# Hybrid convolution, channel attention, causal attention and gated expert block per image

A Trainium2 kernel in raw Bass, and a series of changes to it. Each change is traced through the code, then its result is given.

The kernel loops over B images and takes each through convolution heads with channel attention, a normalisation, causal attention with 6 heads, and gated experts. PE multiplies into eight PSUM banks, ACT and DVE drain the banks and split values into high and low parts, Pool computes reciprocal roots and pads the image, and SP issues most loads and stores. Attention has two passes: pass 1 computes scores in 72 pieces to find row maxima, and the 36 entries of STEPS compute exponentials and weighted values, with the last 42 pieces scheduled among them. Buffers lie at fixed offsets and several share bytes, so the order comes from named semaphores, which a producer raises and a consumer waits for with `wait_ge`. The slots of pass 1 take their banks from the table SLOT_BANK, which PE, DVE and ACT all use.

## The inputs

The reference program's inputs, by name, type and shape:

~~~text
x: float32 [16, 192, 32, 32]
L0_conv_ln_g: float32 [192, 32, 32]
L0_conv_ln_b: float32 [192, 32, 32]
L0_conv_wq_p: float32 [8, 24, 24]
L0_conv_bq_p: float32 [8, 24]
L0_conv_wq_d: float32 [192, 1, 3, 3]
L0_conv_bq_d: float32 [192]
L0_conv_wk_p: float32 [8, 24, 24]
L0_conv_bk_p: float32 [8, 24]
L0_conv_wk_d: float32 [192, 1, 3, 3]
L0_conv_bk_d: float32 [192]
L0_conv_wv_p: float32 [8, 24, 24]
L0_conv_bv_p: float32 [8, 24]
L0_conv_wv_d: float32 [192, 1, 3, 3]
L0_conv_bv_d: float32 [192]
L0_conv_alpha: float32 [8]
L0_conv_w_f: float32 [192, 192]
L0_conv_b_f: float32 [192]
L1_attn_W_qkv: float32 [576, 192]
L1_attn_W_proj: float32 [192, 192]
L1_attn_b_proj: float32 [192]
L1_ffn_gate_w: float32 [192, 4]
L1_ffn_gate_b: float32 [4]
L1_ffn_w1: float32 [4, 192, 768]
L1_ffn_b1: float32 [4, 768]
L1_ffn_w2: float32 [4, 768, 192]
L1_ffn_b2: float32 [4, 192]
~~~

## The kernel

This version passes the check below. Parts that the changes do not touch are left out, as marked.

~~~python
from contextlib import ExitStack
import concourse.bass as bass
from concourse import mybir
F32 = mybir.dt.float32
F32R = mybir.dt.float32r
BF16 = mybir.dt.bfloat16
ALU = mybir.AluOpType
ACT = mybir.ActivationFunctionType
AX = mybir.AxisListType.X
NEG = -3.0e38
P = 128
BANK = 512
def hybrid_block_kernel(nc, x, ln_g, ln_b, conv_w, conv_bias_row, conv_taps, conv_bias, alpha_rows, w_f_t, b_f,
                        w_qkv_a, w_qkv_b, w_proj, w_proj_t, b_proj, gate_w_a, gate_w_b, gate_b, w1_a, w1_b, b1_t,
                        w2, b2, out):
    B, C, SH, SW = x.shape
    N = SH * SW
    NC = N // P
    HALF = C // 2
    NH, HC = conv_w.shape[1], conv_w.shape[0]
    HPH = NH // 2
    CM = conv_w.shape[2]
    PW = SW + 2
    XP = 1160
    SL = SH * PW
    TAPS = [3 * dy + dx for dy in range(3) for dx in range(3)]
    SHIFT = [PW * dy + dx for dy in range(3) for dx in range(3)]
    STACKS = [TAPS[:5], TAPS[5:]]
    KROWS = [(HC + 1) * len(s) for s in STACKS]
    H, D = 6, C // 6
    GROUPS = [[0, 1], [2, 3], [4, 5]]
    SCALE = float(D) ** -0.5
    E = gate_w_a.shape[1]
    HID = w1_a.shape[1] // E
    J = HID // P
    CB = C - P
    QC = N // BANK
    TPC = BANK // P
    NT = QC * E * J
    assert (N, C, CB, QC, HC * NH) == (1024, 192, 64, 2, C) and KROWS[0] <= P
    scratch = nc.dram_tensor("padded_scratch", [C, XP], F32, kind="Internal").ap()
    inside_taps = nc.dram_tensor("inside_taps", [len(TAPS), SL], F32, kind="Internal").ap()
    mask_scratch = nc.dram_tensor("inside_scratch", [XP], F32, kind="Internal").ap()
    with ExitStack() as ctx:
        base = (nc.sbuf_base + 31) // 32 * 32
        place = [0]
        def at(name, shape, dt, offset):
            return nc.alloc_sbuf_tensor_at(name, shape, dt, offset=base + offset)
        def size(shape, dt):
            n = 1
            for s in shape[1:]:
                n *= s
            return (n * (2 if dt == BF16 else 4) + 31) // 32 * 32
        def sb(name, shape, dt=F32):
            t = at(name, shape, dt, place[0])
            place[0] += size(shape, dt)
            return t
        def sb_split(name, shape):
            hi = sb(name + "_hi", shape, F32R)
            src = at(name + "_src", shape, F32, place[0])
            lo = sb(name + "_lo", shape, F32R)
            return hi, lo, src
# ... lines 63 to 112 left out
        R_T = place[0]
# ... lines 114 to 120 left out
        R = place[0]
        K = 1024
        ring = [[at(f"ring{s}_{k}", [P, 2, SL], F32, R + s * 17408 + k * 8704) for k in range(2)] for s in range(2)]
        xhat = at("xhat", [P, NC, 2 * P], F32, R)
        QS = at("QS", [P, H, N], F32R, R)
        KS = at("KS", [P, H, N], F32R, R + 24 * K)
# ... lines 127 to 136 left out
        PT = at("PT", [P, 8, BANK], F32, R + 56 * K)
# ... lines 138 to 152 left out
        ctx.enter_context(nc.sbuf_tensor("whole_map", [P, (R + 75 * K) // 4], F32))
        ps = ctx.enter_context(nc.psum_tensor("ps", [P, 8 * BANK], F32))
        def bank(b, n=1):
            return ps[:, b * BANK:(b + n) * BANK]
        names = []
        def sem(name):
            s = ctx.enter_context(nc.semaphore(name))
            names.append(s)
            return s
# ... lines 162 to 166 left out
        conv_sb, e_sb, mix_sb, T_hi, qk_hi, v_done, mrow_sb, p_sb, unscaled_sb, grow_sb, gexp_sb, gelu_sb, out_sb = map(
            sem, "conv_sb e_sb mix_sb T_hi qk_hi v_done mrow_sb p_sb unscaled_sb grow_sb gexp_sb gelu_sb out_sb".split())
        chain, qkT_sb, lm_sb, attn_sb, attnT_sb, y_sb, veps, xhat_sb, T_lo, qk_lo, mx_sb, mneg_sb, at_sb, o_sb = map(
            sem, "chain qkT_sb lm_sb attn_sb attnT_sb y_sb veps xhat_sb T_lo qk_lo mx_sb mneg_sb at_sb o_sb".split())
        gsub, lo_sb, t_acc, acc_sb, xstat, img_veps, xg_sb, xn_sb = map(
            sem, "gsub lo_sb t_acc acc_sb xstat img_veps xg_sb xn_sb".split())
        rstd_sb, tb_sb, ks_ones, img_rstd, pad_zero, padded = map(sem, "rstd_sb tb_sb ks_ones img_rstd pad_zero padded".split())
        ring_ld = [sem(f"ring_ld{p}") for p in range(4)]
        v_dma = [sem(f"v_dma{p}") for p in range(2)]
        stack_ld = [sem(f"stack_ld{n}") for n in range(3)]
        STACK_LOADS = [16 * 6, 16 * 6, 16 * 12]
        m_ld = [sem(f"m_ld{g}") for g in range(len(GROUPS))]
        b2_ld, x_ld, g_ld, b_ld, scr_w = map(sem, "b2_ld x_ld g_ld b_ld scr_w".split())
        started = sem("started")
# ... lines 181 to 186 left out
        RING = 16 * (len(TAPS) + len(STACKS))
        block = ctx.enter_context(nc.Block())
        def load_ring(sp, p):
            for s, taps in enumerate(STACKS):
                dst = ring[p % 2][s]
                for j, tap in enumerate(taps):
                    src = scratch[2 * p * HC:2 * (p + 1) * HC, SHIFT[tap]:SHIFT[tap] + SL]
                    sp.dma_start(dst[HC * j:HC * (j + 1), :, :],
                                 src.rearrange("(h c) l -> c h l", c=HC)).then_inc(ring_ld[p], 16)
                nt = len(taps)
                sp.dma_start(dst[HC * nt:HC * nt + nt, :, :],
                             inside_taps[taps[0]:taps[0] + nt, :].unsqueeze(1).to_broadcast([nt, 2, SL])
                             ).then_inc(ring_ld[p], 16)
        def load_image(sp, i):
            sp.dma_start(x_sb[:, :, :], x[i].rearrange("(h p) a b -> p h (a b)", h=2)).then_inc(x_ld, 16)
            sp.dma_start(gb_sb[:, :, :], ln_g.rearrange("(h p) a b -> p h (a b)", h=2)).then_inc(g_ld, 16)
        def load_shift(sp):
            sp.wait_ge(xg_sb, 2)
            sp.dma_start(gb_sb[:, :, :], ln_b.rearrange("(h p) a b -> p h (a b)", h=2)).then_inc(b_ld, 16)
        def store_padded(sp):
            sp.wait_ge(padded, 2)
            sp.dma_start(scratch.rearrange("(h p) l -> p h l", h=2), xpad[:, :, :]).then_inc(scr_w, 16)
            sp.wait_ge(scr_w, 16)
        def chained(dve):
            count = [0]
            def link(ins):
                count[0] += 1
                ins.then_inc(chain, 1)
                dve.wait_ge(chain, count[0])
            return link
        def image_norm_steps(dve, link):
            v = nc.vector
            def stats(q):
                if q == 0:
                    dve.wait_ge(x_ld, 16)
                ins = v.bn_stats(pstat[:, q, :], x_sb[:, q // 2, BANK * (q % 2):BANK * (q % 2 + 1)])
                if q == 3:
                    link(ins)
            def partition_mean():
                v.bn_aggr(pmv[:, :], pstat[:, :, :]).then_inc(xstat, 1)
            def deviation():
                dve.wait_ge(xstat, 1)
                dve.wait_ge(stat_ps, 1)
                link(v.tensor_copy(img[:, 0:1], bank(stat_bank)[0:HALF, 0:1]))
                link(v.tensor_tensor(img[:, 1:2], pmv[:, 0:1], img[:, 0:1], ALU.subtract))
                link(v.tensor_tensor(img[:, 2:3], img[:, 1:2], img[:, 1:2], ALU.mult))
                v.tensor_tensor(img[:, 3:4], img[:, 2:3], pmv[:, 1:2], ALU.add).then_inc(xstat, 1)
            def variance():
                dve.wait_ge(stat_ps, 2)
                v.tensor_scalar(img[:, 4:5], bank(stat_bank)[0:HALF, 1:2], 1e-5, None, ALU.add).then_inc(img_veps, 1)
            def gain(h):
                if h == 0:
                    dve.wait_ge(g_ld, 16)
                v.scalar_tensor_tensor(out=x_sb[:, h, :], in0=x_sb[:, h, :], scalar=img[:, 0:1],
                                       in1=gb_sb[:, h, :], op0=ALU.subtract, op1=ALU.mult).then_inc(xg_sb, 1)
            def shift(h):
                if h == 0:
                    dve.wait_ge(b_ld, 16)
                    dve.wait_ge(img_rstd, 1)
                    dve.wait_ge(xg_sb, 2)
                v.scalar_tensor_tensor(out=xn[:, h, :], in0=x_sb[:, h, :], scalar=img[:, 5:6], in1=gb_sb[:, h, :],
                                       op0=ALU.mult, op1=ALU.add).then_inc(xn_sb, 1)
            return stats, partition_mean, deviation, variance, gain, shift
        def start_image(eng, i):
            eng.wait_ge(next_image, i + 1)
            eng.sem_inc(started, 1)
        def average_mean(pe):
            pe.wait_ge(xstat, 1)
            nc.tensor.matmul(bank(stat_bank)[0:HALF, 0:1], ones_avg[:, :], pmv[:, 0:1], start=True, stop=True).then_inc(stat_ps, 1)
        def average_var(pe):
            pe.wait_ge(xstat, 2)
            nc.tensor.matmul(bank(stat_bank)[0:HALF, 1:2], ones_avg[:, :], img[:, 3:4], start=True, stop=True).then_inc(stat_ps, 1)
        def image_rstd(pool):
            pool.wait_ge(img_veps, 1)
            nc.gpsimd.tensor_tensor(img[:, 5:6], img[:, 4:5], minus_half[0:HALF, 0:1], ALU.pow).then_inc(img_rstd, 1)
        def pad_image(pool):
            pool.wait_ge(xn_sb, 2)
            nc.gpsimd.memset(xpad[:, :, :], 0.0).then_inc(pad_zero, 1)
            pool.wait_ge(pad_zero, 1)
            for h in range(2):
                inner = xpad[:, h, 0:PW * (SH + 2)].rearrange("p (a b) -> p a b", b=PW)[:, 1:SH + 1, 1:SW + 1]
                nc.gpsimd.tensor_copy(inner, xn[:, h, :].rearrange("p (a b) -> p a b", b=SW)).then_inc(padded, 1)
        STEPS = [(g, c, kb) for g in range(len(GROUPS)) for c in range(QC) for kb in range(TPC * (c + 1))]
        def half_done(g, c):
            return max(s for s, (gg, cc, _) in enumerate(STEPS) if (gg, cc) == (g, c)) + 1
        def query_range(c, kb):
            off = P * (kb - TPC * c) if kb >= TPC * c else 0
            return off, BANK - off
        PIECES = [(h, qc, k0, min(BANK, P * (qc + 1) - k0))
                  for h in range(H) for qc in range(NC) for k0 in range(0, P * (qc + 1), BANK)]
        PG = len(PIECES) // len(GROUPS)
        SG = len(STEPS) // len(GROUPS)
        LEAD = 6
        PIECES_PER_STEP = 2
        def pass1_schedule():
            before_steps = [("scores", n) for n in range(PG + LEAD)]
            before_steps[PG + 2:PG + 2] = [("maxima", 0, half) for half in range(QC)]
            n, g, at_step = PG + LEAD, 1, []
            for _ in STEPS:
                uses = []
                if g < len(GROUPS) and n >= PG * (g + 1):
                    uses += [("maxima", g, half) for half in range(QC)]
                    g += 1
                more = min(PIECES_PER_STEP, len(PIECES) - n)
                uses += [("scores", n + m) for m in range(more)]
                n += more
                at_step.append(uses)
            return before_steps, at_step
        PASS1_BEFORE, PASS1_AT = pass1_schedule()
        SLOTS = PASS1_BEFORE + [use for uses in PASS1_AT for use in uses]
        SLOT_BANK = {use: n % 4 if n < len(PASS1_BEFORE) else n % 2 for n, use in enumerate(SLOTS)}
        QK_ORDER = [(0, 0), (1, 0), (0, 1), (2, 0), (1, 1), (2, 1)]
        V_FIRST = 6
        QK_FIRST = 2
        LAST_GROUP = len(GROUPS) - 1
        AT_GROUP = QC * LAST_GROUP
        OUT_STEP = SG * LAST_GROUP + 9
        def out_bank(k):
            return k % 2 if k < TPC else 6 + k % 2
        OUT0 = 31
        STAT = 13
        BIAS0 = 8
        def acc_bank(idx, tt):
            return 2 + (TPC * idx + tt) % 6
        stat_use = (STAT // J + 1, 0)
        stat_bank = acc_bank(*stat_use)
        out_use = [(OUT0 // J + 1, 0), (OUT0 // J + 1, 1), (QC * E, 0), (QC * E, 1)]
        T_ORDER = []
        for n in range(NT + 2):
            if n >= J and n % J < 2:
                T_ORDER += [("sum", n // J - 1, 2 * (n % J) + tt, part) for part in (0, 1) for tt in (0, 1)]
            if BIAS0 <= n < BIAS0 + NC * E:
                T_ORDER.append(("bias", n - BIAS0))
        def t_count(*op):
            return T_ORDER.index(op) + 1
        @block.sync
        def _(sp):
# ... lines 324 to 345 left out
            for s, taps in enumerate(STACKS):
                nt = len(taps)
                for j, tap in enumerate(taps):
                    sp.dma_start(wconv[s][HC * j:HC * (j + 1), :, :], conv_w).then_inc(w_ld["conv"], 16)
                    sp.dma_start(wtap[s][HC * j:HC * (j + 1), :, :],
# ... lines 351 to 374 left out
            sp.sem_inc(next_image, 1)
            with sp.Fori(0, B) as i:
                for h in range(NH):
                    if h in (2, 4):
                        p = 2 + (h - 2) // 2
                        sp.wait_ge(conv_ps, h)
                        load_ring(sp, p)
                    sp.wait_ge(conv_sb, h + 1)
                    if h == NH - 1:
                        sp.wait_ge(dram_written, i * (32 * QC) + 16 * len(TAPS))
                    sp.dma_start(vp[HC * (h % HPH):HC * (h % HPH + 1), h // HPH, :],
                                 qkve[h % 2][64:64 + HC, :]).then_inc(v_dma[h % 2], 16)
                def load_queries(j, first, end, signal):
                    for r, part in enumerate((QKh, QKl, QKh)):
                        sp.dma_start(QS[D * r:D * (r + 1), 2 * first + j:2 * end:2, :].bitcast(F32),
                                      part[D * j:D * (j + 1), first:end, :].bitcast(F32)).then_inc(signal, 16)
                def load_keys(j, first, end, signal):
                    for r, part in enumerate((QKh, QKh, QKl)):
                        sp.dma_start(KS[D * r:D * (r + 1), 2 * first + j:2 * end:2, :].bitcast(F32),
                                      part[64 + D * j:64 + D * (j + 1), first:end, :].bitcast(F32)).then_inc(signal, 16)
                def load_maxima(g):
                    sp.wait_ge(mrow_sb, QC * (g + 1))
                    for j, h in enumerate(GROUPS[g]):
                        sp.dma_start(QS[96:98, h, :].bitcast(F32), mrow[g][2 * j:2 * j + 2, :].bitcast(F32)
                                     ).then_inc(m_ld[g], 16)
                sp.wait_ge(qk_lo, QK_ORDER.index((0, 1)) + 1)
                for j in range(2):
                    load_queries(j, 0, 1, stack_ld[j])
                    load_keys(j, 0, 1, stack_ld[j])
                sp.wait_ge(qk_lo, 2 * len(GROUPS))
                for j in range(2):
                    load_queries(j, 1, len(GROUPS), stack_ld[2])
                    load_keys(j, 1, len(GROUPS), stack_ld[2])
                load_maxima(0)
                load_maxima(1)
                load_maxima(2)
                sp.wait_ge(o_ps, NC)
                load_image(sp, (i + 1) % B)
                sp.dma_start(b2_bc[:, :, :], b2.partition_broadcast(P)).then_inc(b2_ld, 16)
                load_shift(sp)
                store_padded(sp)
                sp.wait_ge(lnT_ps, 8)
                for p in range(2):
                    sp.wait_ge(ring_ld[p + 2], RING)
                    load_ring(sp, p)
                def store_output(c):
                    o_img = out[i].rearrange("c a b -> c (a b)")
                    sp.dma_start(o_img[0:P, BANK * c:BANK * (c + 1)], outs_a[:, c, :]).then_inc(dram_written, 16)
                    sp.dma_start(o_img[P:C, BANK * c:BANK * (c + 1)], outs_b[:, c, :]).then_inc(dram_written, 16)
# ... lines 424 to 432 left out
                store_output(1)
            sp.wait_ge(dram_written, B * 32 * QC + 16 * len(TAPS))
        @block.gpsimd
        def _(pool):
# ... lines 437 to 474 left out
            with pool.Fori(0, B) as i:
                start_image(pool, i)
                def token_rstd(count):
                    pool.wait_ge(veps, count)
                    ch = slice(TPC * ((count - 1) % 2), TPC * ((count - 1) % 2 + 1))
                    g.tensor_tensor(rstd[:, 1, ch], rstd[:, 0, ch], minus_half[:, 0:TPC], ALU.pow).then_inc(rstd_sb, 1)
# ... lines 481 to 485 left out
                pool.wait_ge(tb_sb, 1)
                g.memset(KS[96:98, :, :].bitcast(F32), 1.0).then_inc(ks_ones, 1)
                token_rstd(3)
                token_rstd(4)
# ... lines 490 to 492 left out
        def _(dve):
# ... lines 494 to 535 left out
            with dve.Fori(0, B) as i:
# ... lines 537 to 539 left out
                def conv_qk(h):
                    dve.wait_ge(qkT_ps, h + 1)
                    src = bank(4 + h % 2).rearrange("p (k j c) -> p k j c", j=2, c=32)[:, :, :, 0:HC]
                    v.tensor_copy(qkt[:, :, :, HC * h:HC * (h + 1)], src).then_inc(qkT_sb, 1)
                def channel_logits(f):
                    dve.wait_ge(logit_ps, f + 1)
                    link(v.scalar_tensor_tensor(out=lm[:, f, :], in0=bank(6 + f)[0:HALF, 0:HALF],
                                                scalar=ralpha[:, f:f + 1], in1=block_mask[:, :],
                                                op0=ALU.mult, op1=ALU.add))
                    v.tensor_reduce(sm[:, f:f + 1], lm[:, f, :], AX, ALU.max, negate=True).then_inc(lm_sb, 1)
                def channel_attention(f):
                    dve.wait_ge(e_sb, f + 1)
                    link(v.reciprocal(sm[:, 4 + f:5 + f], sm[:, 2 + f:3 + f]))
                    v.tensor_scalar(lm[:, f, :], lm[:, f, :], sm[:, 4 + f:5 + f], None, ALU.mult).then_inc(attn_sb, 1)
                    dve.wait_ge(attnT_ps, f + 1)
                    v.tensor_copy(attn_t[:, f, :], bank(6 + f)[0:HALF, P:P + HALF]).then_inc(attnT_sb, 1)
# ... lines 556 to 563 left out
                def token_stats(k, done, count):
                    dve.wait_ge(done, count)
                    ins = v.bn_stats(tstat[:, k, :], t_sb[:, k, :])
                    if k % TPC:
                        v.bn_aggr(tmv[:, k - 1, :], tstat[:, k - 1, :])
                    link(ins)
                    if k % TPC == TPC - 1:
                        link(v.bn_aggr(tmv[:, k, :], tstat[:, k, :]))
                        ch = slice(k - TPC + 1, k + 1)
                        v.tensor_scalar(rstd[:, 0, ch], tmv[:, ch, 1], 1e-5, None, ALU.add).then_inc(veps, 1)
                def normed(a, j):
                    dve.wait_ge(rstd_sb, 2 * a + j + 1)
                    for k in range(TPC * j, TPC * (j + 1)):
                        v.tensor_scalar(xhat[:, k, 0:C], t_sb[:, k, :], tmv[:, k, 0:1], rstd[:, 1, k:k + 1],
                                        ALU.subtract, ALU.mult)
                        v.tensor_scalar(xhat[:, k, C:2 * P], t_sb[:, k, P:C], tmv[:, k, 0:1], rstd[:, 1, k:k + 1],
                                        ALU.subtract, ALU.mult).then_inc(xhat_sb, 1)
                def low_channels(a, j):
                    cols = slice(BANK * j, BANK * (j + 1))
                    dve.wait_ge(T_hi, 4 * a + 2 * j + 1)
                    v.tensor_tensor(T2[:, cols], bank(4 + 2 * j), T0[:, cols].bitcast(F32), ALU.subtract
                                    ).then_inc(T_lo, 1)
                    dve.wait_ge(T_hi, 4 * a + 2 * j + 2)
                    v.tensor_tensor(T1[64:P, cols], bank(5 + 2 * j)[64:P, :], T1[64:P, cols].bitcast(F32),
                                    ALU.subtract).then_inc(T_lo, 1)
                def low_qk(n):
                    f, nh = QK_ORDER[n]
                    dve.wait_ge(qk_hi, n + 1)
                    v.tensor_tensor(QKl[:, f, BANK * nh:BANK * (nh + 1)], bank(n % 4),
                                    QKh[:, f, BANK * nh:BANK * (nh + 1)].bitcast(F32), ALU.subtract).then_inc(qk_lo, 1)
                def channel_mixed(k):
                    dve.wait_ge(y_ps, k + 1)
                    v.tensor_tensor(t_sb[:, k, :], bank(k % 4)[:, 0:C], bf_bc[:, :], ALU.add).then_inc(y_sb, 1)
                for k in range(NC):
                    channel_mixed(k)
                    if k:
                        token_stats(k - 1, y_sb, k)
                    if k == TPC + 2:
                        normed(0, 0)
                token_stats(NC - 1, y_sb, NC)
                low_channels(0, 0)
                normed(0, 1)
                for n in range(QK_FIRST):
                    low_qk(n)
                low_channels(0, 1)
                for n in range(QK_FIRST, 6):
                    low_qk(n)
                def score_max(n):
                    h, qc, k0, keys = PIECES[n]
                    dve.wait_ge(s_ps, n + 1)
                    dst = mx if k0 == 0 else mx_far
                    v.tensor_reduce(dst[:, qc, h:h + 1], bank(SLOT_BANK["scores", n])[:, 0:keys], AX, ALU.max
                                    ).then_inc(mx_sb, 1)
                def minus_max(g):
                    dve.wait_ge(mx_sb, PG * (g + 1))
                    hs = slice(2 * g, 2 * g + 2)
                    link(v.tensor_tensor(mx[:, TPC:NC, hs], mx[:, TPC:NC, hs], mx_far[:, TPC:NC, hs], ALU.max))
                    src = mx[:, :, hs]
                    link(v.tensor_scalar(mneg[g][:, :, :, 0], src, -1.0, None, ALU.mult))
                    v.scalar_tensor_tensor(out=mneg[g][:, :, :, 1], in0=src, scalar=-1.0,
                                           in1=mneg[g][:, :, :, 0].bitcast(F32),
                                           op0=ALU.mult, op1=ALU.subtract).then_inc(mneg_sb, 1)
                def maxima_of(uses):
                    for use in uses:
                        if use[0] == "scores":
                            score_max(use[1])
                            if (use[1] + 1) % PG == 0:
                                minus_max(use[1] // PG)
                def quarter(n):
                    return slice(BANK // 4 * n, BANK // 4 * (n + 1))
                def reciprocals(g, n):
                    dve.wait_ge(unscaled_sb, QC * (g + 1))
                    link(v.reciprocal(sums[g][:, quarter(n)], sums[g][:, quarter(n)]))
                def scaled(g, c):
                    half = slice(64 * c, 64 * (c + 1))
                    v.tensor_tensor(aTa[64 * g:64 * (g + 1), BANK * c:BANK * (c + 1)], unscaled[g][half, :],
                                    sums[g][half, :], ALU.mult).then_inc(at_sb, 1)
                def last_scaled(c, n):
                    g = LAST_GROUP
                    dve.wait_ge(p_used, half_done(g, c))
                    dve.wait_ge(at_sb, AT_GROUP + TPC * c)
                    link(v.reciprocal(sums[0][0:64, quarter(n)], bank(6 + c)[64:P, quarter(n)]))
                    v.tensor_tensor(aTb[:, BANK * c + P * n:BANK * c + P * (n + 1)], bank(6 + c)[0:64, quarter(n)],
                                    sums[0][0:64, quarter(n)], ALU.mult).then_inc(at_sb, 1)
                maxima_of(PASS1_BEFORE)
                for s, (g, c, kb) in enumerate(STEPS):
                    sg = s % SG
# ... lines 651 to 657 left out
                def attended(k):
                    dve.wait_ge(o_ps, k + 1)
                    v.tensor_tensor(t_sb[:, k, :], bank(out_bank(k))[:, 0:C], t_sb[:, k, :], ALU.add).then_inc(o_sb, 1)
# ... lines 661 to 672 left out
                def attended_pair(k):
                    for kk in (k, k + 1):
                        attended(kk)
                    for kk in (k, k + 1):
                        token_stats(kk, o_sb, kk + 1)
                def onto_tokens(op, k, ins):
                    at = T_ORDER.index(op)
                    before_it = [n for n in range(at) if chunk_of(T_ORDER[n]) == k]
                    if before_it:
                        dve.wait_ge(t_acc, before_it[-1] + 1)
                    ins().then_inc(t_acc, 1)
                def chunk_of(op):
                    return op[1] // E if op[0] == "bias" else TPC * (op[1] // E) + op[2]
# ... lines 686 to 717 left out
                def low_part(n):
                    dve.wait_ge(gelu_sb, n + 1)
                    v.tensor_tensor(g_lo[:, n % 2, :], g32[:, n % 2, :], g_hi[:, n % 2, :].bitcast(F32),
                                    ALU.subtract).then_inc(lo_sb, 1)
# ... lines 722 to 764 left out
        def _(act):
            a = nc.scalar
            act.sem_inc(setup_ready, 1)
            with act.Fori(0, B) as i:
                start_image(act, i)
                def conv_out(h):
                    act.wait_ge(conv_ps, h + 1)
                    if h >= 2:
                        act.wait_ge(qkT_ps, h - 1)
                        act.wait_ge(v_dma[h % 2], 16 * (h // 2))
                    a.activation(qkve[h % 2][:, :], bank(2 * (h % 2), 2)[0:CM, :], ACT.Identity,
                                 bias=convb[:, h:h + 1]).then_inc(conv_sb, 1)
                def channel_exp(f):
                    act.wait_ge(lm_sb, f + 1)
                    a.activation(lm[:, f, :], lm[:, f, :], ACT.Exp, bias=sm[:, f:f + 1],
                                 accum_out=sm[:, 2 + f:3 + f]).then_inc(e_sb, 1)
                def mixing(f):
                    act.wait_ge(mix_ps, f + 1)
                    a.activation(mix[:, f, :], bank(6 + f)[0:HALF, 2 * P:2 * P + C], ACT.Copy).then_inc(mix_sb, 1)
                for h in range(NH):
# ... lines 785 to 789 left out
                mixing(1)
                def high_channels(norm, j):
                    for b, dst in ((4 + 2 * j, T0), (5 + 2 * j, T1)):
                        act.wait_ge(lnT_ps, 4 * norm + b - 3)
                        a.activation(dst[:, BANK * j:BANK * (j + 1)], bank(b), ACT.Copy).then_inc(T_hi, 1)
                def values_out(k):
                    act.wait_ge(v_ps, k + 1)
                    a.activation(v_sb[:, k, :], bank(4 + k % 4)[:, 0:C], ACT.Copy).then_inc(v_done, 1)
                def maxima_row(g, half):
                    act.wait_ge(mT_ps, QC * g + half + 1)
                    a.activation(mrow[g][:, BANK * half:BANK * (half + 1)],
                                 bank(SLOT_BANK["maxima", g, half])[0:2 * len(GROUPS[g]), :], ACT.Copy
                                 ).then_inc(mrow_sb, 1)
                def half_out(g, c):
                    act.wait_ge(p_used, half_done(g, c))
                    half = slice(64 * c, 64 * (c + 1))
                    a.activation(unscaled[g][half, :], bank(6 + c)[0:64, :], ACT.Copy)
                    a.activation(sums[g][half, :], bank(6 + c)[64:P, :], ACT.Copy).then_inc(unscaled_sb, 1)
                high_channels(0, 0)
                for n in range(6):
                    if n == QK_FIRST:
                        high_channels(0, 1)
                    f, nh = QK_ORDER[n]
                    act.wait_ge(qk_ps, n + 1)
                    a.activation(QKh[:, f, BANK * nh:BANK * (nh + 1)], bank(n % 4), ACT.Copy).then_inc(qk_hi, 1)
                for k in range(V_FIRST):
                    values_out(k)
                for half in range(QC):
                    maxima_row(0, half)
                for k in range(V_FIRST, NC):
                    values_out(k)
                for signal, loads in zip(stack_ld, STACK_LOADS):
                    act.wait_ge(signal, loads)
                for s, (g, c, kb) in enumerate(STEPS):
                    off, w = query_range(c, kb)
                    act.wait_ge(st_ps, s + 1)
                    if s >= 4:
                        act.wait_ge(p_used, s - 3)
                    a.activation(PT[:, 2 * (s % 4):2 * (s % 4) + 2, 0:w],
                                 bank(2 + 2 * (s % 2), 2).rearrange("p (h q) -> p h q", h=2)[:, :, 0:w],
                                 ACT.Exp, scale=SCALE).then_inc(p_sb, 1)
                    for use in PASS1_AT[s]:
                        if use[0] == "maxima":
                            maxima_row(*use[1:])
                    if g < LAST_GROUP and s % SG == TPC + 1:
                        half_out(g, 0)
                    if g and s % SG == 1:
                        half_out(g - 1, 1)
                high_channels(1, 0)
                def outputs(c):
                    for part, rows, dst in ((0, P, outs_a[:, c, :]), (1, CB, outs_b[:, c, :])):
                        act.wait_ge(outT_ps, 2 * c + part + 1)
                        a.activation(dst, bank(acc_bank(*out_use[2 * c + part]))[0:rows, :], ACT.Copy
                                     ).then_inc(out_sb, 1)
                def gate_rows():
                    for c in range(QC):
                        act.wait_ge(gate_ps, c + 1)
                        a.activation(grow[:, c, :], bank(6 + c)[0:E, :], ACT.Copy).then_inc(grow_sb, 1)
                def gate_exp():
                    act.wait_ge(gsub, 1)
                    a.activation(gx[:, :, :], gs[:, :, :], ACT.Exp).then_inc(gexp_sb, 1)
                for n in range(NT):
                    e, j = n // J % E, n % J
                    act.wait_ge(up_ps, n + 1)
                    if n >= 2:
                        act.wait_ge(down_ps, n - 1)
                        act.wait_ge(lo_sb, n - 1)
                    b1 = b1_sb[:, e * J + j:e * J + j + 1]
                    a.activation(g32[:, n % 2, :], bank(n % 2), ACT.Gelu, bias=b1)
# ... lines 859 to 869 left out
        def _(pe):
# ... lines 871 to 883 left out
            with pe.Fori(0, B) as i:
# ... lines 885 to 913 left out
                def attention_transpose(f):
                    pe.wait_ge(attn_sb, f + 1)
                    t.transpose(bank(6 + f)[0:HALF, P:P + HALF], lm[:, f, :], ident[0:HALF, 0:HALF]).then_inc(attnT_ps, 1)
                def mixing(f):
                    pe.wait_ge(attnT_sb, f + 1)
                    t.matmul(bank(6 + f)[0:HALF, 2 * P:2 * P + C], attn_t[:, f, :], wf_t[:, f, :],
                             start=True, stop=True).then_inc(mix_ps, 1)
# ... lines 921 to 927 left out
                def last_heads(k):
                    t.matmul(bank(k % 4)[:, 0:C], vp[:, 1, P * k:P * (k + 1)], mix[:, 1, :], start=False, stop=True,
                             skip_group_check=True).then_inc(y_ps, 1)
# ... lines 931 to 955 left out
                def norm_transposes(norm, j):
                    pe.wait_ge(xhat_sb, NC * norm + TPC * (j + 1))
                    for b, c0 in ((4 + 2 * j, 0), (5 + 2 * j, P)):
                        for kk in range(TPC):
                            last = t.transpose(bank(b)[:, P * kk:P * (kk + 1)],
                                               xhat[:, TPC * j + kk, c0:c0 + P], ident[:, :])
                        last.then_inc(lnT_ps, 1)
                norm_transposes(0, 0)
                def parts(wa_hi, wa_lo, wb_hi, wb_lo):
                    return ((T0, wa_hi), (T0, wa_lo), (T2, wa_hi), (T1, wb_hi), (T1, wb_lo))
                qkv = parts(wqa_hi, wqa_lo, wqb_hi, wqb_lo)
                def queries_keys(n):
                    f, nh = QK_ORDER[n]
                    if f == 0:
                        pe.wait_ge(T_lo, 2 * (nh + 1))
                        pe.wait_ge(T_hi, 2 * (nh + 1))
                    if n >= 4:
                        pe.wait_ge(qk_lo, n - 3)
                    if n == 0:
                        pe.wait_ge(y_sb, NC)
                    for m, (act_part, w_part) in enumerate(qkv):
                        last = t.matmul(bank(n % 4), w_part[:, P * f:P * (f + 1)],
                                        act_part[:, BANK * nh:BANK * (nh + 1)], start=m == 0, stop=m == 4)
                    last.then_inc(qk_ps, 1)
                def values_of_tokens(k):
                    if k >= 4:
                        pe.wait_ge(v_done, k - 3)
                    for m, (act_part, w_part) in enumerate(qkv):
                        last = t.matmul(bank(4 + k % 4)[:, 0:C], act_part[:, P * k:P * (k + 1)],
                                        w_part[:, 2 * C:3 * C], start=m == 0, stop=m == 4)
                    last.then_inc(v_ps, 1)
                for n in range(QK_FIRST):
                    queries_keys(n)
                norm_transposes(0, 1)
                for n in range(QK_FIRST, 6):
                    queries_keys(n)
                for k in range(V_FIRST):
                    values_of_tokens(k)
                def bank_read(b, end):
                    uses = [use for use in SLOTS[:end] if SLOT_BANK[use] == b]
                    if uses:
                        kind, *n = uses[-1]
                        if kind == "scores":
                            pe.wait_ge(mx_sb, n[0] + 1)
                        else:
                            pe.wait_ge(mrow_sb, QC * n[0] + n[1] + 1)
                def query_scores(n):
                    h, qc, k0, keys = PIECES[n]
                    b = SLOT_BANK["scores", n]
                    if n == 0:
                        pe.wait_ge(qk_lo, 6)
                    if qc == 0 and h < len(stack_ld):
                        pe.wait_ge(stack_ld[h], STACK_LOADS[h])
                    bank_read(b, SLOTS.index(("scores", n)))
                    o = bank(b)
                    diagonal = k0 + keys == P * (qc + 1)
                    last = t.matmul(o[:, 0:keys], QS[0:96, h, P * qc:P * (qc + 1)], KS[0:96, h, k0:k0 + keys],
                                    start=True, stop=not diagonal, skip_group_check=True)
                    if diagonal:
                        last = t.matmul(o[:, keys - P:keys], ident_bf[:, :], keep_q[:, :], start=False, stop=True,
                                        skip_group_check=True)
                    last.then_inc(s_ps, 1)
                def transposed_maxima(g, half):
                    b = SLOT_BANK["maxima", g, half]
                    bank_read(b, SLOTS.index(("maxima", g, half)))
                    pe.wait_ge(mneg_sb, g + 1)
                    for kk in range(TPC):
                        last = t.matmul(bank(b)[0:2 * len(GROUPS[g]), P * kk:P * (kk + 1)],
                                        mneg[g][:, TPC * half + kk, :, :].rearrange("p h r -> p (h r)"), ident_r[:, :],
                                        start=True, stop=True)
                    last.then_inc(mT_ps, 1)
                def pass1(uses):
                    for use in uses:
                        if use[0] == "scores":
                            query_scores(use[1])
                        else:
                            transposed_maxima(*use[1:])
                pass1(PASS1_BEFORE[:PG])
                pass1(PASS1_BEFORE[PG:])
                for k in range(V_FIRST, NC):
                    values_of_tokens(k)
                pe.wait_ge(v_done, NC)
                pe.wait_ge(ks_ones, 1)
                def scores(s):
                    g, c, kb = STEPS[s]
                    off, w = query_range(c, kb)
                    if s >= 2:
                        pe.wait_ge(p_sb, s - 1)
                    if s == 0:
                        for b in (2, 3):
                            bank_read(b, len(PASS1_BEFORE))
                    if c == 0 and kb == 0:
                        pe.wait_ge(m_ld[g], 16 * len(GROUPS[g]))
                    diagonal = kb >= TPC * c
                    for j, h in enumerate(GROUPS[g]):
                        o = bank(2 + 2 * (s % 2) + j)
                        last = t.matmul(o[:, 0:w], KS[0:98, h, P * kb:P * (kb + 1)],
                                        QS[0:98, h, BANK * c + off:BANK * (c + 1)], start=True, stop=not diagonal,
                                        skip_group_check=True)
                        if diagonal:
                            last = t.matmul(o[:, 0:P], ident_bf[:, :], keep_k[:, :], start=False, stop=True,
                                            skip_group_check=True)
                    last.then_inc(st_ps, 1)
                def values(s):
                    g, c, kb = STEPS[s]
                    off, w = query_range(c, kb)
                    first, end = kb == 0, kb == TPC * (c + 1) - 1
                    if first and g:
                        pe.wait_ge(unscaled_sb, QC * (g - 1) + c + 1)
                    pe.wait_ge(p_sb, s + 1)
                    for row0, w_of in ((0, lambda h: v_sb[:, kb, D * h:D * (h + 1)]), (64, lambda h: ones32[:, :])):
                        for j, h in enumerate(GROUPS[g]):
                            last = t.matmul(bank(6 + c)[row0 + D * j:row0 + D * (j + 1), off:BANK], w_of(h),
                                            PT[:, 2 * (s % 4) + j, 0:w], start=first, stop=end,
                                            skip_group_check=True)
                    last.then_inc(p_used, 1)
                def output_projection(k):
                    pe.wait_ge(at_sb, AT_GROUP + (TPC if k < TPC else TPC + 1 if k == TPC else NC))
                    if k == 0:
                        pe.wait_ge(mrow_sb, QC * len(GROUPS))
                    if k % TPC >= 2:
                        pe.wait_ge(o_sb, k - 1)
# ... lines 1078 to 1090 left out
                def gate_scores():
                    for c in range(QC):
                        for m, (act_part, w_part) in enumerate(parts(wga_hi, wga_lo, wgb_hi, wgb_lo)):
                            last = t.matmul(bank(6 + c)[0:E, :], w_part[:, :], act_part[:, BANK * c:BANK * (c + 1)],
                                            start=m == 0, stop=m == 4)
                        last.then_inc(gate_ps, 1)
                def gate_transposes():
                    pe.wait_ge(grow_sb, QC)
                    for k in range(NC):
                        last = t.transpose(bank(6)[:, E * k:E * (k + 1)],
                                           grow[:, k // TPC, P * (k % TPC):P * (k % TPC + 1)], ident[0:E, 0:E])
                    last.then_inc(gateT_ps, 1)
# ... lines 1103 to 1110 left out
                def bank_free(idx, tt, sums=True):
# ... lines 1112 to 1116 left out
                    if sums and (idx, tt) in out_use:
                        pe.wait_ge(out_sb, out_use.index((idx, tt)) + 1)
                def down(n, pairs):
                    idx, j = n // J, n % J
# ... lines 1121 to 1180 left out
def kernel(**inputs):
# ... lines 1182 to 1188 left out
    def per_kind(parts):
        pad = np.zeros(parts[0].shape[:-1] + (32 - hc,), f)
        return np.ascontiguousarray(np.concatenate([parts[0], pad, parts[1], pad, parts[2]], axis=-1))
# ... lines 1192 to 1200 left out
    def ab(m):
        return np.ascontiguousarray(m[:128]), np.ascontiguousarray(np.concatenate([m[128:], m[128:]]))
# ... lines 1203 to 1218 left out
    aps = [nc.dram_tensor(k, v.shape, mybir.dt.from_np(v.dtype), kind="ExternalInput").ap() for k, v in arrays.items()]
    out = nc.dram_tensor("out", a["x"].shape, F32, kind="ExternalOutput").ap()
# ... lines 1221 to 1224 left out
~~~

## The check

Each version is built for the chip and then run in the instruction-level simulator with its race detector on. The run must end, and the outputs must be finite and agree with the reference within bounds. A version can fail by a data race (a PSUM bank conflict among them), a semaphore race, a deadlock, NaN or inf, wrong values, a read of memory that it has not written, or a refusal by the build. The simulator fills memory that was never written with NaN and refuses most reads of bytes that still belong to an earlier tile.

## Change 1, to the kernel above

~~~diff
--- before.py
+++ after.py
@@ -279,8 +279,8 @@
         LEAD = 6
         PIECES_PER_STEP = 2
         def pass1_schedule():
-            before_steps = [("scores", n) for n in range(PG + LEAD)]
-            before_steps[PG + 2:PG + 2] = [("maxima", 0, half) for half in range(QC)]
+            before_steps = [("scores", n) for n in range(PG)] + [("maxima", 0, half) for half in range(QC)]
+            before_steps += [("scores", PG + n) for n in range(LEAD)]
             n, g, at_step = PG + LEAD, 1, []
             for _ in STEPS:
                 uses = []
@@ -296,7 +296,7 @@
         SLOTS = PASS1_BEFORE + [use for uses in PASS1_AT for use in uses]
         SLOT_BANK = {use: n % 4 if n < len(PASS1_BEFORE) else n % 2 for n, use in enumerate(SLOTS)}
         QK_ORDER = [(0, 0), (1, 0), (0, 1), (2, 0), (1, 1), (2, 1)]
-        V_FIRST = 6
+        V_FIRST = 8
         QK_FIRST = 2
         LAST_GROUP = len(GROUPS) - 1
         AT_GROUP = QC * LAST_GROUP
~~~

The two transposed_maxima slots of group 0 move to directly after that group's scores in PASS1_BEFORE, and V_FIRST becomes 8, so every value tile is computed before pass 1 and drained before maxima_row. Two things are to be checked: whether each bank in SLOT_BANK is read before its next writer under the new slot order, and whether the v_ps and v_done waits of values_of_tokens and values_out can all be met.

PASS1_BEFORE still holds 24 + 2 + 6 = 32 entries, and the two maxima now stand in slots 24 and 25, which `n % 4` puts in banks 0 and 1. The earlier users of those banks are scores 20 and 21. `bank_read` waits for `mx_sb` 21 and 22, and `pe.wait_ge(mneg_sb, g + 1)` follows all 24 maxima. The next writers are scores 26 and 27 in slots 28 and 29. There `bank_read` finds the maxima as last use and waits for `mrow_sb` 1 and 2. Scores 24 and 25 take banks 2 and 3 after `mx_sb` 23 and 24. DVE and ACT index the same `SLOT_BANK`, so every bank is read before it is rewritten.

PE issues value tiles 0 to 7 before any slot. Tiles 4 to 7 wait for `v_done` 1 to 4, which `values_out(0)` to `values_out(3)` raise on `v_ps` 1 to 4. ACT's first loop waits for `v_ps` 1 to 8 in the same order, and both second loops are `range(8, 8)`. `v_done` reaches 8, and ACT goes on to `maxima_row`, which scores 26 and 27 need.

Verdict: it passes the check.

Result: the version passed the check.

## Change 2, to the kernel above

~~~diff
--- before.py
+++ after.py
@@ -296,8 +296,8 @@
         SLOTS = PASS1_BEFORE + [use for uses in PASS1_AT for use in uses]
         SLOT_BANK = {use: n % 4 if n < len(PASS1_BEFORE) else n % 2 for n, use in enumerate(SLOTS)}
         QK_ORDER = [(0, 0), (1, 0), (0, 1), (2, 0), (1, 1), (2, 1)]
-        V_FIRST = 6
-        QK_FIRST = 2
+        V_FIRST = 8
+        QK_FIRST = 3
         LAST_GROUP = len(GROUPS) - 1
         AT_GROUP = QC * LAST_GROUP
         OUT_STEP = SG * LAST_GROUP + 9
~~~

V_FIRST becomes 8, so all value tiles come before pass 1, and QK_FIRST becomes 3, so three entries of QK_ORDER come before the second-half transposes and channel splits. Two things are to be checked: whether v_done and v_ps can advance with all eight tiles ahead of pass 1, and whether every T_lo and T_hi wait in the first QK_FIRST queries_keys calls is met by work issued before it.

Value tile k lies in bank `4 + k % 4`, and tiles 4 to 7 wait for `v_done` 1 to 4. `values_out(0)` to `values_out(3)` raise those counts on `v_ps` 1 to 4. Neither loop waits for a signal from pass 1, so eight tiles ahead of it close no circle.

`QK_ORDER[2]` is `(0, 1)`, so `queries_keys(2)` has f = 0 and nh = 1 and executes `pe.wait_ge(T_lo, 2 * (nh + 1))`, a wait for 4. With QK_FIRST at 3 this call stands before `norm_transposes(0, 1)`. Only `low_channels(0, 0)` has run, so `T_lo` is 2.

The other two increments come from `low_channels(0, 1)`, which DVE issues after `low_qk(2)`. That call waits for `qk_hi` 3. ACT raises it in its third QKh copy, which waits for `qk_ps` 3, and PE raises that only at the end of `queries_keys(2)`. Besides, `low_channels(0, 1)` needs `T_hi` 3 and so `lnT_ps` 3, which comes from the `norm_transposes(0, 1)` held behind PE's wait. PE, DVE and ACT wait on one another for ever.

Verdict: it deadlocks.

Result: the version deadlocked.

~~~text
DeadlockException: Deadlock detected!
simulate(): machine quiescent with 35 timeline(s) still parked — deadlock:
  core 0 I-1440: parked on SemWait { wait: SyncWait { sync_type: semaphore, id: 107, ant_name: Some("qk_ps"), wait_mode: sem_ge_imm, wait_value: Some(3), wait_reg: None }, receive_overhead_ns: 8 }
  core 0 I-1442: parked on DeviceAcquire { device: Engine { engine: Activation, component: WAIT_STAGE }, role: OTHER, parts: DeviceParts { mask: 65535, mode: 0 } }
  core 0 I-1444: parked on DeviceAcquire { device: Engine { engine: Activation, component: WAIT_STAGE }, role: OTHER, parts: DeviceParts { mask: 65535, mode: 0 } }
  core 0 I-1446: parked on DeviceAcquire { device: Engine { engine: Activation, component: WAIT_STAGE }, role: OTHER, parts: DeviceParts { mask: 65535, mode: 0 } }
[cut]
~~~

## Change 3, to the kernel above

This one passes the check and is taken as given; a later change starts from it.

~~~diff
--- before.py
+++ after.py
@@ -296,7 +296,7 @@
         SLOTS = PASS1_BEFORE + [use for uses in PASS1_AT for use in uses]
         SLOT_BANK = {use: n % 4 if n < len(PASS1_BEFORE) else n % 2 for n, use in enumerate(SLOTS)}
         QK_ORDER = [(0, 0), (1, 0), (0, 1), (2, 0), (1, 1), (2, 1)]
-        V_FIRST = 6
+        V_FIRST = 8
         QK_FIRST = 2
         LAST_GROUP = len(GROUPS) - 1
         AT_GROUP = QC * LAST_GROUP
@@ -596,10 +596,10 @@
                     v.tensor_tensor(t_sb[:, k, :], bank(k % 4)[:, 0:C], bf_bc[:, :], ALU.add).then_inc(y_sb, 1)
                 for k in range(NC):
                     channel_mixed(k)
+                    if k == TPC + 1:
+                        normed(0, 0)
                     if k:
                         token_stats(k - 1, y_sb, k)
-                    if k == TPC + 2:
-                        normed(0, 0)
                 token_stats(NC - 1, y_sb, NC)
                 low_channels(0, 0)
                 normed(0, 1)
~~~

## Change 4, on top of change 1

~~~diff
--- before.py
+++ after.py
@@ -203,6 +203,14 @@
         def load_shift(sp):
             sp.wait_ge(xg_sb, 2)
             sp.dma_start(gb_sb[:, :, :], ln_b.rearrange("(h p) a b -> p h (a b)", h=2)).then_inc(b_ld, 16)
+        def load_queries(eng, j, first, end, signal):
+            for r, part in enumerate((QKh, QKl, QKh)):
+                eng.dma_start(QS[D * r:D * (r + 1), 2 * first + j:2 * end:2, :].bitcast(F32),
+                              part[D * j:D * (j + 1), first:end, :].bitcast(F32)).then_inc(signal, 16)
+        def load_keys(eng, j, first, end, signal):
+            for r, part in enumerate((QKh, QKh, QKl)):
+                eng.dma_start(KS[D * r:D * (r + 1), 2 * first + j:2 * end:2, :].bitcast(F32),
+                              part[64 + D * j:64 + D * (j + 1), first:end, :].bitcast(F32)).then_inc(signal, 16)
         def store_padded(sp):
             sp.wait_ge(padded, 2)
             sp.dma_start(scratch.rearrange("(h p) l -> p h l", h=2), xpad[:, :, :]).then_inc(scr_w, 16)
@@ -296,8 +304,7 @@
         SLOTS = PASS1_BEFORE + [use for uses in PASS1_AT for use in uses]
         SLOT_BANK = {use: n % 4 if n < len(PASS1_BEFORE) else n % 2 for n, use in enumerate(SLOTS)}
         QK_ORDER = [(0, 0), (1, 0), (0, 1), (2, 0), (1, 1), (2, 1)]
-        V_FIRST = 8
-        QK_FIRST = 2
+        QK_FIRST = 1
         LAST_GROUP = len(GROUPS) - 1
         AT_GROUP = QC * LAST_GROUP
         OUT_STEP = SG * LAST_GROUP + 9
@@ -384,14 +391,6 @@
                         sp.wait_ge(dram_written, i * (32 * QC) + 16 * len(TAPS))
                     sp.dma_start(vp[HC * (h % HPH):HC * (h % HPH + 1), h // HPH, :],
                                  qkve[h % 2][64:64 + HC, :]).then_inc(v_dma[h % 2], 16)
-                def load_queries(j, first, end, signal):
-                    for r, part in enumerate((QKh, QKl, QKh)):
-                        sp.dma_start(QS[D * r:D * (r + 1), 2 * first + j:2 * end:2, :].bitcast(F32),
-                                      part[D * j:D * (j + 1), first:end, :].bitcast(F32)).then_inc(signal, 16)
-                def load_keys(j, first, end, signal):
-                    for r, part in enumerate((QKh, QKh, QKl)):
-                        sp.dma_start(KS[D * r:D * (r + 1), 2 * first + j:2 * end:2, :].bitcast(F32),
-                                      part[64 + D * j:64 + D * (j + 1), first:end, :].bitcast(F32)).then_inc(signal, 16)
                 def load_maxima(g):
                     sp.wait_ge(mrow_sb, QC * (g + 1))
                     for j, h in enumerate(GROUPS[g]):
@@ -399,12 +398,11 @@
                                      ).then_inc(m_ld[g], 16)
                 sp.wait_ge(qk_lo, QK_ORDER.index((0, 1)) + 1)
                 for j in range(2):
-                    load_queries(j, 0, 1, stack_ld[j])
-                    load_keys(j, 0, 1, stack_ld[j])
+                    load_queries(sp, j, 0, 1, stack_ld[j])
                 sp.wait_ge(qk_lo, 2 * len(GROUPS))
                 for j in range(2):
-                    load_queries(j, 1, len(GROUPS), stack_ld[2])
-                    load_keys(j, 1, len(GROUPS), stack_ld[2])
+                    load_queries(sp, j, 1, len(GROUPS), stack_ld[2])
+                    load_keys(sp, j, 1, len(GROUPS), stack_ld[2])
                 load_maxima(0)
                 load_maxima(1)
                 load_maxima(2)
@@ -812,11 +810,16 @@
                     f, nh = QK_ORDER[n]
                     act.wait_ge(qk_ps, n + 1)
                     a.activation(QKh[:, f, BANK * nh:BANK * (nh + 1)], bank(n % 4), ACT.Copy).then_inc(qk_hi, 1)
-                for k in range(V_FIRST):
+                act.wait_ge(qk_lo, QK_ORDER.index((0, 1)) + 1)
+                for j in range(2):
+                    load_keys(act, j, 0, 1, stack_ld[j])
+                for k in range(TPC):
+                    values_out(k)
+                for k in range(TPC, TPC + 2):
                     values_out(k)
                 for half in range(QC):
                     maxima_row(0, half)
-                for k in range(V_FIRST, NC):
+                for k in range(TPC + 2, NC):
                     values_out(k)
                 for signal, loads in zip(stack_ld, STACK_LOADS):
                     act.wait_ge(signal, loads)
@@ -989,7 +992,7 @@
                 norm_transposes(0, 1)
                 for n in range(QK_FIRST, 6):
                     queries_keys(n)
-                for k in range(V_FIRST):
+                for k in range(TPC):
                     values_of_tokens(k)
                 def bank_read(b, end):
                     uses = [use for use in SLOTS[:end] if SLOT_BANK[use] == b]
@@ -1031,9 +1034,12 @@
                         else:
                             transposed_maxima(*use[1:])
                 pass1(PASS1_BEFORE[:PG])
-                pass1(PASS1_BEFORE[PG:])
-                for k in range(V_FIRST, NC):
+                for k in range(TPC, TPC + 2):
                     values_of_tokens(k)
+                pass1(PASS1_BEFORE[PG:PG + QC])
+                for k in range(TPC + 2, NC):
+                    values_of_tokens(k)
+                pass1(PASS1_BEFORE[PG + QC:])
                 pe.wait_ge(v_done, NC)
                 pe.wait_ge(ks_ones, 1)
                 def scores(s):
~~~

Head 0 and 1 key loads move to ACT's DMA queue, QK_FIRST becomes 1, and the value tiles are interleaved with slices of PASS1_BEFORE. Two things are to be checked: whether load_keys on ACT starts only after QKh and QKl are complete for f = 0, with stack_ld reaching STACK_LOADS, and whether PE's order of values_of_tokens and transposed_maxima agrees with ACT's values_out and maxima_row.

ACT executes `act.wait_ge(qk_lo, QK_ORDER.index((0, 1)) + 1)`, a wait for 3. The first three `low_qk` calls are `(0, 0)`, `(1, 0)` and `(0, 1)`, and each waited for its `qk_hi`, so both halves of f = 0 are complete in QKh and QKl. ACT's copies stand before this wait, so DVE can meet it. Per head SP adds 3 × 16 and ACT 3 × 16 to `stack_ld[j]`: 96, as STACK_LOADS asks. `stack_ld[2]` gets 2 × 6 × 16 = 192 from SP. With QK_FIRST at 1, `queries_keys(2)` still follows `norm_transposes(0, 1)`, and `low_channels(0, 1)` needs only work issued before it.

PE's order is tiles 0 to 3, 24 scores, tiles 4 and 5, two maxima, tiles 6 and 7, then six scores. ACT's order is the key loads, tiles 0 to 5, two `maxima_row` calls, tiles 6 and 7. The key loads precede `values_out(4)`, so the scores can run. Tiles 4 to 7 need `v_done` 1 to 4 from tiles 0 to 3. Scores 26 and 27 wait for `mrow_sb` 1 and 2, which ACT reaches after `v_ps` 6.

Verdict: it passes the check.

Result: the version passed the check.

## Change 5, to the kernel above

~~~diff
--- before.py
+++ after.py
@@ -596,10 +596,10 @@
                     v.tensor_tensor(t_sb[:, k, :], bank(k % 4)[:, 0:C], bf_bc[:, :], ALU.add).then_inc(y_sb, 1)
                 for k in range(NC):
                     channel_mixed(k)
+                    if k == TPC + 1:
+                        normed(0, 0)
                     if k:
                         token_stats(k - 1, y_sb, k)
-                    if k == TPC + 2:
-                        normed(0, 0)
                 token_stats(NC - 1, y_sb, NC)
                 low_channels(0, 0)
                 normed(0, 1)
~~~

On DVE, normed(0, 0) moves from after token_stats(TPC + 1) to just after channel_mixed(TPC + 1), ahead of token_stats(TPC). Two things are to be checked: whether the veps increment that leads to rstd_sb reaching 1 is issued before normed(0, 0) waits for it, and whether the bytes of xhat, shared with ring, have no reader left at the earlier point.

Iteration k of DVE's loop calls `token_stats(k - 1, y_sb, k)`. `token_stats(3)` therefore belongs to iteration 4; it aggregates tmv 3, writes `rstd[:, 0, ch]` for chunks 0 to 3 and raises `veps` to 1. The moved `normed(0, 0)` stands in iteration 5 and waits for `rstd_sb` 1, which `token_rstd` raises once `veps` is 1. Nothing in `token_stats(4)` or `token_stats(5)` feeds that wait, and neither changes tmv 0 to 3.

`xhat` has 8 × 256 × 4 = 8192 bytes at R, inside `ring[0][0]` with 8704. Its last contents are heads 4 and 5, loaded for p = 2. In its head loop SP refills a ring after `sp.wait_ge(conv_ps, h)`, so `conv_ps` counts finished readers. `conv_out` waits for `conv_ps`, and the `vp` loads wait for `conv_sb`. `channel_mixed(5)` waits for `y_ps` 6, a product of `last_heads` with `vp[:, 1, ...]`, which holds heads 4 to 7, so the readers are done. The next refill waits for `lnT_ps` 8, after both rounds of transposes. The bytes are free at the new point.

Verdict: it passes the check.

Result: the version passed the check.

## Change 6, on top of change 3

~~~diff
--- before.py
+++ after.py
@@ -596,10 +596,10 @@
                     v.tensor_tensor(t_sb[:, k, :], bank(k % 4)[:, 0:C], bf_bc[:, :], ALU.add).then_inc(y_sb, 1)
                 for k in range(NC):
                     channel_mixed(k)
-                    if k == TPC + 1:
-                        normed(0, 0)
                     if k:
                         token_stats(k - 1, y_sb, k)
+                    if k == TPC + 2:
+                        normed(0, 0)
                 token_stats(NC - 1, y_sb, NC)
                 low_channels(0, 0)
                 normed(0, 1)
~~~

On DVE, normed(0, 0) moves back to its place after token_stats(TPC + 1), while V_FIRST stays at 8. Two things are to be checked: whether rstd_sb, tmv and xhat_sb serve normed(0, 0) and norm_transposes(0, 0) at that place, and whether all eight values_of_tokens and values_out calls can finish before pass 1 and the maxima_row calls begin.

`normed(0, 0)` stands in iteration 6 after `token_stats(5)`. `veps` became 1 in `token_stats(3)`, iteration 4, so Pool's `token_rstd` can raise `rstd_sb` to 1. `token_stats(4)` aggregates nothing, because `k % TPC` is 0, and `token_stats(5)` writes tmv 4. The tmv 0 to 3 that `normed(0, 0)` reads stay as they were. Its four chunks raise `xhat_sb` to 4, the count for which `norm_transposes(0, 0)` waits. `low_channels(0, 0)`, which needs those transposes through `T_hi`, comes later on DVE, so no wait runs backwards.

PE issues tiles 0 to 7 before `pass1(PASS1_BEFORE[:PG])`, and ACT drains them before `maxima_row(0, half)`. Tiles 4 to 7 wait for `v_done` 1 to 4, raised by draining tiles 0 to 3 from the same banks. These calls wait on nothing that pass 1 raises. The second loops are `range(8, 8)`, and `v_done` reaches 8. The maxima lie in slots 26 and 27, banks 2 and 3. Scores 28 and 29 reuse those banks after `mrow_sb` 1 and 2, and ACT is by then free to raise them.

Verdict: it passes the check.

Result: the version passed the check.

## Change 7, on top of change 5

~~~diff
--- before.py
+++ after.py
@@ -296,7 +296,7 @@
         SLOTS = PASS1_BEFORE + [use for uses in PASS1_AT for use in uses]
         SLOT_BANK = {use: n % 4 if n < len(PASS1_BEFORE) else n % 2 for n, use in enumerate(SLOTS)}
         QK_ORDER = [(0, 0), (1, 0), (0, 1), (2, 0), (1, 1), (2, 1)]
-        V_FIRST = 6
+        V_FIRST = 7
         QK_FIRST = 2
         LAST_GROUP = len(GROUPS) - 1
         AT_GROUP = QC * LAST_GROUP
~~~

V_FIRST becomes 7, so one more value tile is computed before pass 1's early slots and drained before maxima_row, and only the last follows them. Two things are to be checked: whether PE's values_of_tokens and ACT's values_out split at the same k around transposed_maxima and maxima_row, and whether values_of_tokens(6) writes its bank only after v_done shows that the bank's earlier tile was drained.

Both engines split at the same name. PE runs `for k in range(V_FIRST)` for tiles 0 to 6, then the 32 slots, then tile 7. ACT drains tiles 0 to 6, runs `maxima_row(0, 0)` and `maxima_row(0, 1)`, then drains tile 7. Before the slots PE raises `v_ps` to 7, and ACT asks for no more than 7 before `maxima_row`. The maxima occupy slots 26 and 27 in banks 2 and 3. Scores 28 and 29 in slots 30 and 31 wait for `mrow_sb` 1 and 2, and ACT raises these before its wait for `v_ps` 8. PE therefore gets past the slots to tile 7, and ACT's last drain follows.

`values_of_tokens(6)` writes bank 6 after `pe.wait_ge(v_done, k - 3)`, a wait for 3. Tile 2 held that bank, and the third `v_done` increment comes from `values_out(2)`, which reads it. Tile 7 in bank 7 waits for 4, raised by `values_out(3)`. Pass 1's slots use banks 0 to 3 only, so they do not touch these tiles. `v_done` reaches 8 for `pe.wait_ge(v_done, NC)`.

Verdict: it passes the check.

Result: the version passed the check.

## Change 8, on top of change 1

~~~diff
--- before.py
+++ after.py
@@ -296,7 +296,7 @@
         SLOTS = PASS1_BEFORE + [use for uses in PASS1_AT for use in uses]
         SLOT_BANK = {use: n % 4 if n < len(PASS1_BEFORE) else n % 2 for n, use in enumerate(SLOTS)}
         QK_ORDER = [(0, 0), (1, 0), (0, 1), (2, 0), (1, 1), (2, 1)]
-        V_FIRST = 8
+        V_FIRST = 7
         QK_FIRST = 2
         LAST_GROUP = len(GROUPS) - 1
         AT_GROUP = QC * LAST_GROUP
~~~

V_FIRST goes from 8 to 7, so the last value tile is computed after pass 1's early slots and drained after the maxima_row calls. Two things are to be checked: whether ACT reaches maxima_row without waiting on a v_ps count that PE raises only later, and whether v_done reaches NC before scores and values reuse the banks concerned.

PE issues tiles 0 to 6, then all 32 slots, then tile 7; ACT drains tiles 0 to 6, runs two `maxima_row` calls and then drains tile 7. Before `maxima_row` ACT waits for `v_ps` up to 7, and PE raises exactly 7 ahead of the slots. The maxima stand in slots 24 and 25, banks 0 and 1. Scores 26 and 27 in slots 28 and 29 need `mrow_sb` 1 and 2, which ACT raises without waiting for `v_ps` 8. PE then finishes the slots and issues tile 7, which gives the eighth count.

Tile 7 goes to bank 7 after `v_done` 4, raised when `values_out(3)` read that bank. `values_out(7)` follows on `v_ps` 8 and brings `v_done` to 8. `pe.wait_ge(v_done, NC)` stands after tile 7 and before `scores(0)`, so banks 4 and 5 of `scores(1)` and banks 6 and 7 of `values` are drained when they are written. For banks 2 and 3, `scores(0)` calls `bank_read` and waits for `mx_sb` 29 and 30, the reads of scores 28 and 29.

Verdict: it passes the check.

Result: the version passed the check.

## Change 9, on top of change 7

~~~diff
--- before.py
+++ after.py
@@ -596,17 +596,17 @@
                     v.tensor_tensor(t_sb[:, k, :], bank(k % 4)[:, 0:C], bf_bc[:, :], ALU.add).then_inc(y_sb, 1)
                 for k in range(NC):
                     channel_mixed(k)
-                    if k == TPC + 1:
-                        normed(0, 0)
                     if k:
                         token_stats(k - 1, y_sb, k)
+                    if k == TPC + 2:
+                        normed(0, 0)
                 token_stats(NC - 1, y_sb, NC)
                 low_channels(0, 0)
                 normed(0, 1)
-                for n in range(QK_FIRST):
+                for n in range(3):
                     low_qk(n)
                 low_channels(0, 1)
-                for n in range(QK_FIRST, 6):
+                for n in range(3, 6):
                     low_qk(n)
                 def score_max(n):
                     h, qc, k0, keys = PIECES[n]
@@ -806,13 +806,14 @@
                     a.activation(unscaled[g][half, :], bank(6 + c)[0:64, :], ACT.Copy)
                     a.activation(sums[g][half, :], bank(6 + c)[64:P, :], ACT.Copy).then_inc(unscaled_sb, 1)
                 high_channels(0, 0)
+                high_channels(0, 1)
                 for n in range(6):
-                    if n == QK_FIRST:
-                        high_channels(0, 1)
-                    f, nh = QK_ORDER[n]
+                    f, nh = n % 3, n // 3
                     act.wait_ge(qk_ps, n + 1)
                     a.activation(QKh[:, f, BANK * nh:BANK * (nh + 1)], bank(n % 4), ACT.Copy).then_inc(qk_hi, 1)
-                for k in range(V_FIRST):
+                for k in range(TPC):
+                    values_out(k)
+                for k in range(TPC, TPC + 2):
                     values_out(k)
                 for half in range(QC):
                     maxima_row(0, half)
~~~

normed(0, 0) moves back, DVE splits low_qk at 3, and ACT runs high_channels(0, 1) before the QKh copies, indexes QKh by n % 3, n // 3, and drains TPC + 2 value tiles before maxima_row. Two things are to be checked: whether low_qk and the QKh copies follow queries_keys' QK_ORDER without a wait cycle, and whether the values_out loops cover every k so that v_done reaches NC.

PE still follows QK_ORDER with QK_FIRST at 2: two calls, `norm_transposes(0, 1)`, then `queries_keys(2)`, which is `(0, 1)` and waits for `T_lo` 4. `low_channels(0, 0)` gave 2. The other two come from `low_channels(0, 1)`, which DVE now issues after `low_qk(2)`. That call waits for `qk_hi` 3; ACT's third copy, which would raise it, waits for `qk_ps` 3; and only `queries_keys(2)` brings `qk_ps` from 2 to 3. PE waits on DVE, DVE on ACT, and ACT on PE, so the circle is closed. `high_channels(0, 1)` is no part of it, since `lnT_ps` 4 was already issued.

The drain loops hold a second fault. `range(TPC)`, `range(TPC, TPC + 2)` and `range(V_FIRST, NC)` with V_FIRST at 7 cover tiles 0 to 5 and 7, so `v_done` would stop at 7 against the wait for NC. ACT would also store entry 2 at f = 2, nh = 0, while PE computed `(0, 1)`. The circle is met first, because `queries_keys(2)` precedes every value tile on PE.

Verdict: it deadlocks.

Result: the version deadlocked.

~~~text
DeadlockException: Deadlock detected!
simulate(): machine quiescent with 35 timeline(s) still parked — deadlock:
  core 0 I-1444: parked on SemWait { wait: SyncWait { sync_type: semaphore, id: 107, ant_name: Some("qk_ps"), wait_mode: sem_ge_imm, wait_value: Some(3), wait_reg: None }, receive_overhead_ns: 8 }
  core 0 I-1446: parked on DeviceAcquire { device: Engine { engine: Activation, component: WAIT_STAGE }, role: OTHER, parts: DeviceParts { mask: 65535, mode: 0 } }
  core 0 I-1448: parked on DeviceAcquire { device: Engine { engine: Activation, component: WAIT_STAGE }, role: OTHER, parts: DeviceParts { mask: 65535, mode: 0 } }
  core 0 I-1450: parked on DeviceAcquire { device: Engine { engine: Activation, component: WAIT_STAGE }, role: OTHER, parts: DeviceParts { mask: 65535, mode: 0 } }
[cut]
~~~
